# A change to a kernel

A Trainium2 kernel in Tile. Each change is traced through the code before it is run; then its result is given, and at the end why.

## The inputs

From the reference program:

~~~python
kernel_name = 'mk_gnn_resnorm_d1_gnn_r8_42d599'
_drawn_inputs = setup_inputs
def setup_inputs(seed: int=0):
    np.random.seed(seed)
    _w = jnp.asarray
    def _rec_inputs():
        import jax
        import jax.numpy as jnp
        _gk = jax.random.key(seed)
        x = -0.000202 + 1 * jax.random.normal(jax.random.fold_in(_gk, 1), (6250, 128), jnp.float32)
        src = jax.random.randint(jax.random.fold_in(_gk, 2), (100000,), 0, 6250, jnp.int32)
        dst = jnp.minimum((6250 * jax.random.uniform(jax.random.fold_in(_gk, 3), (100000,)) ** 2.0).astype(jnp.int32), 49999)
        _o = jnp.argsort(dst, stable=True)
        src = src[_o]
        dst = dst[_o]
        return (x, src, dst)
    x, src, dst = _rec_inputs()
    def _L0_gnn_setup():
        import jax, jax.numpy as jnp
        import numpy as np
        N_NODES = 6250
        N_EDGES = 100000
        NODE_DIM = 128
        HIDDEN = 256
        def _glorot(key, shape):
            fan_in, fan_out = (shape[0], shape[1])
            lim = np.sqrt(6.0 / (fan_in + fan_out)).astype(np.float32)
            return jax.random.uniform(key, shape, jnp.float32, -lim, lim)
        key = jax.random.key(seed)
        ks = jax.random.split(key, 12)
        node_features = jax.random.normal(ks[0], (N_NODES, NODE_DIM), jnp.float32)
        edge_index = jax.random.randint(ks[1], (2, N_EDGES), 0, N_NODES, jnp.int64)
        return {'node_features': node_features, 'edge_index': edge_index, 'Wm1': _glorot(ks[2], (2 * NODE_DIM, HIDDEN)), 'bm1': jnp.zeros((HIDDEN,), jnp.float32), 'Wm2': _glorot(ks[3], (HIDDEN, HIDDEN)), 'bm2': jnp.zeros((HIDDEN,), jnp.float32), 'Wm3': _glorot(ks[4], (HIDDEN, NODE_DIM)), 'bm3': jnp.zeros((NODE_DIM,), jnp.float32), 'Wn1': _glorot(ks[5], (2 * NODE_DIM, HIDDEN)), 'bn1': jnp.zeros((HIDDEN,), jnp.float32), 'Wn2': _glorot(ks[6], (HIDDEN, NODE_DIM)), 'bn2': jnp.zeros((NODE_DIM,), jnp.float32)}
    _L0_gnn_all = _L0_gnn_setup()
    _L0_gnn_in = {k: v for k, v in _L0_gnn_all.items() if k in ('Wm1', 'bm1', 'Wm2', 'bm2', 'Wm3', 'bm3', 'Wn1', 'bn1', 'Wn2', 'bn2')}
    del _L0_gnn_all
    return {'x': x, 'src': src, 'dst': dst, 'L0_gnn_Wm1': _L0_gnn_in['Wm1'], 'L0_gnn_bm1': _L0_gnn_in['bm1'], 'L0_gnn_Wm2': _L0_gnn_in['Wm2'], 'L0_gnn_bm2': _L0_gnn_in['bm2'], 'L0_gnn_Wm3': _L0_gnn_in['Wm3'], 'L0_gnn_bm3': _L0_gnn_in['bm3'], 'L0_gnn_Wn1': _L0_gnn_in['Wn1'], 'L0_gnn_bn1': _L0_gnn_in['bn1'], 'L0_gnn_Wn2': _L0_gnn_in['Wn2'], 'L0_gnn_bn2': _L0_gnn_in['bn2']}
def setup_inputs(seed=0):
    import zlib
    import numpy as np
    out = dict(_drawn_inputs(seed))
    spreads = {'L0_gnn_bm1': (0.0, 0.79),
     'L0_gnn_bm2': (0.0, 0.382),
     'L0_gnn_bm3': (0.0, 0.382),
     'L0_gnn_bn1': (0.0, 0.1),
     'L0_gnn_bn2': (0.0, 0.1)}
    factors = {}
    for name, (base, spread) in spreads.items():
        noise = np.random.default_rng([zlib.crc32(name.encode()), seed]).standard_normal(out[name].shape)
        drawn = base * np.exp(spread * noise) if base else spread * noise
        out[name] = jnp.asarray(drawn.astype(out[name].dtype))
    for name, factor in factors.items():
        out[name] = (out[name] * factor).astype(out[name].dtype)
    return out
~~~

## The kernel

This version passes the check below.

~~~python
from contextlib import ExitStack
import concourse.bass as bass
import concourse.tile as tile
from concourse import mybir
from concourse.bass import ds
from concourse.masks import make_identity
from concourse._compat import with_exitstack
F32 = mybir.dt.float32
BF16 = mybir.dt.bfloat16
I32 = mybir.dt.int32
AF = mybir.ActivationFunctionType
ALU = mybir.AluOpType
AX = mybir.AxisListType
ENG = mybir.EngineType
PSUM = bass.MemoryType.PSUM
DRAM = bass.MemoryType.DRAM
P = 128
EPS = 1e-5
NONE = 16384
WN = 32
WB = 21
@with_exitstack
def kernel_body(
    ctx: ExitStack,
    tc: tile.TileContext,
    x: bass.AP,
    src: bass.AP,
    dst: bass.AP,
    wm1: bass.AP,
    bm1: bass.AP,
    wm2: bass.AP,
    bm2: bass.AP,
    wm3: bass.AP,
    bm3: bass.AP,
    wn1: bass.AP,
    bn1: bass.AP,
    wn2: bass.AP,
    bn2: bass.AP,
    out: bass.AP,
):
    nc = tc.nc
    N, D = x.shape
    E = src.shape[0]
    H = wm1.shape[1]
    HC = H // P
    GT = 4
    GE = GT * P
    NG = -(-E // GE)
    NGF = E // GE
    LAST = E - NGF * GE
    LT = -(-LAST // P)
    NT = -(-N // P)
    NTF = N // P
    NPAD = NT * P
    NQ = 2 * WN
    R = NG // 2
    assert D == P and HC == 2 and NG == NGF + 1 and NG == 2 * R and R <= P
    assert LT == 2 and N < NONE and GT * WN == P
    assert N - 1 + WB + 1 <= NPAD and 3 * WB + 1 == NQ
    const = ctx.enter_context(tc.tile_pool(name="const", bufs=1))
    dram = ctx.enter_context(tc.tile_pool(name="dram", bufs=1, space=DRAM))
    srcT = const.tile([P, NG, GT], I32, name="srcT")
    dloc = const.tile([P, NG, GT], F32, name="dloc")
    pbase = const.tile([P, NG, 2], F32, name="pbase")
    tilei = const.tile([1, NG * GT], I32, name="tilei")
    morei = const.tile([1, NG], I32, name="morei")
    groups_i = const.tile([1, 1], I32, name="groups_i")
    x_sb = const.tile([P, NT, D], F32, name="x_sb")
    xT = const.tile([P, NT * P], F32, name="xT")
    acc = const.tile([P, HC + 1, NPAD], F32, name="acc")
    atab = dram.tile([NT * P, H], F32, name="atab")
    btab = dram.tile([NPAD, 3, H], BF16, name="btab")
    rtab = dram.tile([NT * P], F32, name="rtab")
    ident = const.tile([P, P], F32, name="ident")
    make_identity(nc, ident)
    ones = const.tile([P, P], F32, name="ones")
    nc.vector.memset(ones, 1.0)
    iota_n = const.tile([P, 1, WN], F32, name="iota_n")
    nc.gpsimd.iota(iota_n, pattern=[[0, 1], [1, WN]], base=0, channel_multiplier=0,
                   allow_small_or_imprecise_dtypes=True)
    nc.vector.memset(iota_n[:, :, WB:], 4.0 * NONE)
    p_i = const.tile([P, 1], I32, name="p_i")
    for h in range(2):
        nc.gpsimd.iota(p_i[h * NQ:(h + 1) * NQ, :], pattern=[[0, 1]], base=0, channel_multiplier=1)
    nc.vector.tensor_scalar(p_i, p_i, 43.0, None, op0=ALU.mult)
    nc.vector.tensor_scalar(p_i, p_i, 7, None, op0=ALU.logical_shift_right)
    iota_p = const.tile([P, 1], F32, name="iota_p")
    past = const.tile([P, 1], F32, name="past")
    nc.vector.tensor_copy(iota_p, p_i)
    nc.vector.tensor_scalar(past, iota_p, float(WB), 4.0 * NONE, op0=ALU.is_ge, op1=ALU.mult)
    nc.vector.tensor_add(iota_p, iota_p, past)
    eps = const.tile([P, 1], F32, name="eps")
    nc.vector.memset(eps, EPS)
    def load_rows(eng, t, edges):
        row = 2 * GE
        full = E // row // 16 * 16
        eng.dma_start(t[:full, :], edges[: full * row].rearrange("(r e) -> r e", e=row))
        for r in range(full, R):
            n = min(row, E - r * row)
            eng.dma_start(t[r:r + 1, :n], edges[r * row:r * row + n].rearrange("(r e) -> r e", r=1))
    w1 = const.tile([P, 2, H], F32, name="w1")
    w2 = const.tile([P, HC, H], F32, name="w2")
    w3 = const.tile([P, HC, D], F32, name="w3")
    b1 = const.tile([P, HC], F32, name="b1")
    b2 = const.tile([P, HC], F32, name="b2")
    nb2 = const.tile([P, 1, H], F32, name="nb2")
    b3 = const.tile([P, 1], F32, name="b3")
    b23 = const.tile([P, 1], F32, name="b23")
    bu1 = const.tile([P, HC], F32, name="bu1")
    bu2 = const.tile([P, 1, D], F32, name="bu2")
    edge = ExitStack()
    ld = edge.enter_context(tc.tile_pool(name="ld", bufs=4, side="right"))
    with tc.tile_pool(name="prep", bufs=1) as prep, tc.tile_pool(
        name="brow", bufs=5
    ) as brow, tc.tile_pool(name="pp", bufs=4, space=PSUM) as pp, tc.tile_pool(
        name="pb", bufs=3, space=PSUM
    ) as pb:
        src_i = prep.tile([R, 2 * GE], I32, name="src_i")
        dst_i = prep.tile([R, 2 * GE], I32, name="dst_i", tag="dst_i")
        tail = E // (2 * GE) // 16 * 16
        nc.vector.memset(src_i[tail:, :], 0)
        nc.vector.memset(dst_i[tail:, :], NONE)
        with tc.high_priority():
            nc.scalar.dma_start(w1, wm1.rearrange("(k p) h -> p k h", p=P))
            load_rows(nc.scalar, dst_i, dst)
            load_rows(nc.gpsimd, src_i, src)
            with nc.allow_non_contiguous_dma(reason="a bias, one value a partition"):
                nc.gpsimd.dma_start(b1, bm1.rearrange("(c p) -> p c", p=P))
                nc.gpsimd.dma_start(b2, bm2.rearrange("(c p) -> p c", p=P))
                nc.gpsimd.dma_start(b3, bm3.rearrange("(c p) -> p c", p=P))
                nc.gpsimd.dma_start(bu1, bn1.rearrange("(c p) -> p c", p=P))
            nc.gpsimd.dma_start(nb2[:, 0, :], bm2.rearrange("(o h) -> o h", o=1).to_broadcast([P, H]))
            nc.gpsimd.dma_start(bu2[:, 0, :], bn2.rearrange("(o h) -> o h", o=1).to_broadcast([P, D]))
            t = 0
            for n in (2, 2, 4, 8, 8, 8, 8, 8):
                n = min(n, NTF - t)
                nc.sync.dma_start(
                    x_sb[:, t:t + n, :],
                    x[t * P:(t + n) * P, :].rearrange("(t p) d -> p t d", p=P),
                )
                t += n
            assert t == NTF
            nc.sync.dma_start(x_sb[:N - NTF * P, NTF, :], x[NTF * P:, :])
        nc.sync.dma_start(w2, wm2.rearrange("(k p) h -> p k h", p=P))
        nc.sync.dma_start(w3, wm3.rearrange("(k p) h -> p k h", p=P))
        nc.vector.memset(xT[:, N:], 0.0)
        PIECE = NPAD // 8
        for c in range(HC + 1):
            for k in range(8):
                nc.gpsimd.memset(acc[:, c, k * PIECE:(k + 1) * PIECE], 0.0)
        dst_f = prep.tile([R, 2, GE], F32, name="dst_f")
        nc.vector.tensor_copy(dst_f.rearrange("r s e -> r (s e)"), dst_i)
        RT = 2 * GT
        RW = RT + 2
        lm = prep.tile([R, RW, 1], F32, name="lm")
        least = lm[:, :RT, 0]
        most = prep.tile([R, RT], F32, name="most")
        real = prep.tile([R, 2, GE], F32, name="real", tag="dst_i")
        nc.vector.tensor_reduce(least, dst_f.rearrange("r s (j e) -> r (s j) e", j=GT), AX.X, ALU.min)
        nc.vector.tensor_scalar_min(least, least, float(N - 1))
        nc.vector.scalar_tensor_tensor(real, dst_f, float(N), dst_f, op0=ALU.is_lt, op1=ALU.mult)
        nc.vector.tensor_reduce(most, real.rearrange("r s (j e) -> r (s j) e", j=GT), AX.X, ALU.max)
        src_f = prep.tile([R, 2, GT, P], F32, name="src_f", tag="dst_i")
        for s in range(2):
            nc.vector.tensor_copy(src_f[:, s].rearrange("r u (h e) -> r u h e", h=2),
                                  src_i[:, s * GE:(s + 1) * GE].rearrange("r (h u e) -> r u h e", h=2, u=GT))
        span_i = prep.tile([R, RT], I32, name="span_i")
        nc.vector.tensor_tensor(most, most, least, op=ALU.max)
        nc.vector.tensor_sub(most, most, least)
        nc.vector.tensor_scalar(span_i, most, 5.0, 0.0, op0=ALU.subtract, op1=ALU.max)
        nc.vector.tensor_scalar(span_i, span_i, 4, None, op0=ALU.logical_shift_right)
        more = prep.tile([R, RT], F32, name="more")
        nc.vector.tensor_copy(more, span_i)
        nc.vector.tensor_reduce(lm[:, RT:, 0], more.rearrange("r (s j) -> r s j", s=2), AX.X, ALU.max)
        order = ExitStack()
        order.enter_context(tc.manual_schedule(engines={ENG.PE}))
        FIRST = 12
        def products(t0, m, k):
            pbt = pb.tile([P, 2, H], F32, name="pbt")
            for a in range(m):
                nc.tensor.matmul(pbt[:, a, :], xT[:, (t0 + a) * P:(t0 + a + 1) * P], w1[:, k, :],
                                 start=True, stop=True)
            return pbt
        def a_table(t0):
            m = min(2, NT - t0)
            pbt = products(t0, m, 0)
            bt = brow.tile([P, 2 * 3 * H], BF16, name="bt")
            rows = bt[:, :2 * 2 * H].bitcast(F32).rearrange("p (t h) -> p t h", t=2)
            if t0 >= FIRST and t0 // 2 % 3:
                nc.vector.tensor_copy(rows[:, :m], pbt[:, :m])
            else:
                nc.scalar.copy(rows[:, :m], pbt[:, :m])
            nc.sync.dma_start(atab[t0 * P:(t0 + m) * P, :].rearrange("(t p) h -> p t h", p=P), rows[:, :m])
        def b_table(t0):
            m = min(2, NT - t0)
            pbt = products(t0, m, 1)
            bt = brow.tile([P, 2 * 3 * H], BF16, name="bt").rearrange("p (t c h) -> p t c h", t=2, c=3)
            rest = brow.tile([P, 2, H], F32, name="rest", bufs=2)
            nc.scalar.copy(bt[:, :m, 0], pbt[:, :m])
            nc.vector.tensor_sub(rest[:, :m], pbt[:, :m], bt[:, :m, 0])
            nc.scalar.copy(bt[:, :m, 1], rest[:, :m])
            nc.vector.tensor_sub(bt[:, :m, 2], rest[:, :m], bt[:, :m, 1])
            nc.scalar.dma_start(btab[t0 * P:(t0 + m) * P].rearrange("(t p) c h -> p t c h", p=P), bt[:, :m])
        def turn(t0):
            m = min(4, NT - t0)
            pt = pp.tile([P, 4, P], F32, name="pt", tag="pp")
            for i in range(m):
                n = min(P, N - (t0 + i) * P)
                nc.tensor.transpose(pt[:, i, :n], x_sb[:n, t0 + i, :], ident[:n, :n])
            w = min(m * P, N - t0 * P)
            nc.scalar.copy(xT[:, t0 * P:t0 * P + w], pt.rearrange("p i n -> p (i n)")[:, :w])
        def a_rows(t0):
            if t0 + 4 < NT:
                turn(t0 + 4)
            for t in range(t0, min(t0 + 4, NT), 2):
                a_table(t)
        turn(0)
        for t0 in range(0, FIRST, 4):
            a_rows(t0)
        def spread_out(k, n):
            diag = prep.tile([R, GT, R], F32, name="diag", bufs=2)
            nc.vector.tensor_tensor(diag[:, :n], ident[:R, :R].rearrange("p (o r) -> p o r", o=1).to_broadcast([R, n, R]),
                                    lm[:, k:k + n].to_broadcast([R, n, R]), op=ALU.mult)
            spread = pp.tile([P, GT, R], F32, name="spread", tag="pp")
            nc.tensor.matmul(spread[:, :n], ones[:R, :], diag[:, :n], start=True, stop=True)
            return spread[:, :n]
        base = prep.tile([P, R, RT], F32, name="base")
        for k in range(2):
            spread = spread_out(k * GT, GT)
            nc.vector.tensor_copy(base[:, :, k * GT:(k + 1) * GT], spread.rearrange("p w r -> p r w"))
        nc.vector.tensor_copy(tilei, base[0:1].rearrange("p r w -> p (r w)"))
        for h in range(2):
            half = slice(h * 2 * WN, (h + 1) * 2 * WN)
            for k in range(2):
                nc.vector.tensor_scalar(pbase[half, :, k].rearrange("p (r s) -> p r s", s=2),
                                        base[half, :, 2 * h + k::GT], iota_p[half], None, op0=ALU.add)
        spread = spread_out(RT, 2)
        more_w = prep.tile([1, NG], F32, name="more_w")
        nc.vector.tensor_copy(more_w.rearrange("p (r w) -> p r w", w=2), spread[0:1].rearrange("p w r -> p r w"))
        nc.vector.tensor_copy(morei, more_w)
        most_more = prep.tile([1, 1], F32, name="most_more")
        nc.vector.tensor_reduce(most_more, more_w[:, :NGF], AX.X, ALU.max)
        nc.vector.tensor_scalar(groups_i, most_more, 1.0, float(NGF), op0=ALU.min, op1=ALU.mult)
        for s in range(2):
            ps = pp.tile([P, GT, R], F32, name="ps", tag="pp")
            pd = pp.tile([P, GT, R], F32, name="pd", tag="pp")
            for j in range(GT):
                nc.tensor.transpose(pd[:, j, :], dst_f[:, s, j * P:(j + 1) * P], ident[:R, :R])
                nc.tensor.transpose(ps[:, j, :], src_f[:, s, j, :], ident[:R, :R])
            nc.vector.tensor_copy(
                srcT.rearrange("p (r s) j -> p s j r", s=2)[:, s], ps)
            nc.vector.tensor_sub(
                dloc.rearrange("p (r s) j -> p s j r", s=2)[:, s], pd,
                base[:, :, s * GT:(s + 1) * GT].rearrange("p r j -> p j r"))
        for t0 in range(FIRST, NT, 4):
            a_rows(t0)
        pb3 = pp.tile([P, 1], F32, name="pb3", tag="pp")
        for c in range(HC):
            nc.tensor.matmul(pb3, w3[:, c, :], b2[:, c:c + 1], start=(c == 0), stop=(c == HC - 1))
        nc.vector.tensor_add(b23, b3, pb3)
        nc.vector.tensor_scalar(nb2, nb2, -1.0, None, op0=ALU.mult)
        for t0 in range(0, NT, 2):
            b_table(t0)
    dst_row = dst.rearrange("(o e) -> o e", o=1)
    late = ctx.enter_context(tc.tile_pool(name="late", bufs=1))
    wu1 = w1
    wu2 = late.tile([P, HC, D], F32, name="wu2")
    nc.sync.dma_start(wu1, wn1.rearrange("(k p) h -> p k h", p=P))
    nc.sync.dma_start(wu2, wn2.rearrange("(k p) h -> p k h", p=P))
    with edge, tc.tile_pool(name="wk", bufs=2) as wk, tc.tile_pool(
        name="p1", bufs=4, space=PSUM
    ) as p1, tc.tile_pool(name="p2", bufs=2, space=PSUM) as p2, tc.tile_pool(
        name="pa", bufs=2, space=PSUM
    ) as pa:
        NH2 = 4
        h2s = [wk.tile([P, GT, H + 1], F32, name=f"h2_{i}", bufs=1) for i in range(NH2)]
        for t in h2s:
            nc.vector.memset(t[:, :, H:], 1.0)
        def fetch(idx, nt, firsts):
            ag = ld.tile([P, GT, H], F32, name="ag", bufs=4)
            for j in range(GT):
                nc.gpsimd.indirect_dma_start(
                    out=ag[:, j, :], out_offset=None, in_=atab[:, :],
                    in_offset=bass.IndirectOffsetOnAxis(ap=idx[:, j:j + 1], axis=0))
            bw = ld.tile([P, 2, H], BF16, name="bw", bufs=4)
            for j, first in enumerate(firsts):
                terms = btab[ds(first, WB + 1)].rearrange("n c h -> (n c) h")
                nc.sync.dma_start(bw[j // 2 * NQ:(j // 2 + 1) * NQ, j % 2, :], terms[:NQ])
            return ag, bw
        def destinations(g, ng):
            db = ld.tile([P, 2, 2 * P], I32, name="db", bufs=2)
            for h in range(2):
                edges = dst_row[:, ds(g * GE, ng * GE)].rearrange("o (s e) -> o s e", s=ng)
                edges = edges[:, :, h * 2 * P:(h + 1) * 2 * P]
                nc.scalar.dma_start(db[h * NQ:(h + 1) * NQ, :ng, :], edges.to_broadcast([NQ, ng, 2 * P]))
            return [db[:, k, :] for k in range(ng)]
        def last_destinations():
            db = ld.tile([P, 2, 2 * P], I32, name="db", bufs=2)
            nc.vector.memset(db, NONE)
            nc.scalar.dma_start(db[:NQ, 0, :LAST], dst_row[:, NGF * GE:].to_broadcast([NQ, LAST]))
            return [db[:, 0, :]]
        def hot(db, pb_cols, dl, nt):
            n = nt * WN
            oht = wk.tile([P, 2, P], BF16, name="oht", bufs=4)
            for k in range(2):
                nc.vector.tensor_scalar(oht[:n, k, :], db[:n, k * P:(k + 1) * P], pb_cols[:n, k:k + 1], None,
                                        op0=ALU.is_equal)
            oh = wk.tile([P, GT, WN], F32, name="oh", bufs=6)
            nc.vector.tensor_tensor(oh[:, :nt, :], iota_n.to_broadcast([P, nt, WN]),
                                    dl.rearrange("p (j o) -> p j o", o=1).to_broadcast([P, nt, WN]),
                                    op=ALU.is_equal)
            return oht, oh
        halves = [slice(h * NQ, (h + 1) * NQ) for h in range(2)]
        def first_layer(groups):
            phs = [[p1.tile([P, HC, 2 * P], F32, name="ph") for _ in range(nt // 2)] for _, _, _, nt in groups]
            for (ag, bw, oht, nt), ph in zip(groups, phs):
                for c in range(HC):
                    for u in range(GT):
                        for h in range(nt // 2):
                            nc.tensor.matmul(ph[h][:, c, u * NQ:(u + 1) * NQ], ag[halves[h], u, c * P:(c + 1) * P],
                                             ident[halves[h], halves[h]], is_transpose=True,
                                             start=(c == 0 and u == 0), stop=False, skip_group_check=True)
            h1s = []
            for (ag, bw, oht, nt), ph in zip(groups, phs):
                for c in range(HC):
                    for k in range(2):
                        for h in range(nt // 2):
                            nc.tensor.matmul(ph[h][:, c, k * P:(k + 1) * P], bw[halves[h], k, c * P:(c + 1) * P],
                                             oht[halves[h], k, :], start=False, stop=True, skip_group_check=True)
                h1 = wk.tile([P, HC, GE], F32, name="h1", bufs=4)
                for c in range(HC):
                    for h in range(nt // 2):
                        nc.scalar.activation(h1[:, c, h * 2 * P:(h + 1) * 2 * P], ph[h][:, c, :], AF.Relu,
                                             bias=b1[:, c:c + 1])
                h1s.append(h1)
            return h1s
        def second_layer(h1, h2, nt):
            for j0 in range(0, nt, 2):
                ph2 = p2.tile([P, 2, H], F32, name="ph2")
                for a in range(2):
                    for c in range(HC):
                        nc.tensor.matmul(ph2[:, a, :], h1[:, c, (j0 + a) * P:(j0 + a + 1) * P],
                                         w2[:, c, :], start=(c == 0), stop=(c == HC - 1))
                nc.vector.tensor_tensor(h2[:, j0:j0 + 2, :H], ph2, nb2.to_broadcast([P, 2, H]), op=ALU.max)
        def sums(oh, h2, nt):
            n = nt * WN
            pg = pa.tile([P, H + 1], F32, name="pg")
            for j in range(nt):
                nc.tensor.matmul(pg[j * WN:(j + 1) * WN, :], oh[:, j, :], h2[:, j, :],
                                 start=True, stop=True, skip_group_check=True)
            part = wk.tile([P, H + 1], F32, name="part")
            nc.scalar.copy(part[:n, :], pg[:n, :])
            return part
        def add_up(groups):
            pts = [pa.tile([P, 2, HC + 1, NQ], F32, name="pt", tag="pg") for _ in range(2)]
            for a, (part, _, nt) in enumerate(groups):
                for c in range(HC + 1):
                    for h in range(nt // 2):
                        rows = part[halves[h], c * P:(c + 1) * P] if c < HC else part[halves[h], H:].to_broadcast([NQ, P])
                        nc.tensor.matmul(pts[h][:, a, c, :], rows, ident[halves[h], halves[h]], is_transpose=True,
                                         start=True, stop=True, skip_group_check=True)
            for a, (_, firsts, _) in enumerate(groups):
                for j, first in enumerate(firsts()):
                    window = acc[:, :, ds(first, WB)]
                    k = j % 2 * WN
                    nc.vector.tensor_add(window, window, pts[j // 2][:, a, :, k:k + WB])
        def load_bases(ap, n, engine):
            return [nc.values_load(
                ap[:, k:k + 1], engines=(engine,), min_val=0, max_val=N - 1,
                skip_runtime_bounds_check_because="the least of a window's destinations, or that "
                "and further windows, held to the nodes") for k in range(n)]
        x2 = x_sb
        def double(t):
            n = min(P, N - t * P)
            nc.vector.scalar_tensor_tensor(x2[:n, t, :], x_sb[:n, t, :], 2.0, bu2[:n, 0, :],
                                           op0=ALU.mult, op1=ALU.add)
        def bases(g, nt, engine):
            return load_bases(tilei[0:1, g * GT:(g + 1) * GT], nt, engine)
        st = {}
        for i in range(R + 4):
            for t in range(2 * i - 4, 2 * i - 2):
                if 0 <= t < NT:
                    double(t)
            if i < R:
                st[i] = []
                full = min(2, NGF - 2 * i)
                dbs = destinations(2 * i, full)
                if full < 2:
                    dbs += last_destinations()
                for g in (2 * i, 2 * i + 1):
                    nt = GT if g < NGF else LT
                    st[i].append(dict(g=g, nt=nt, got=fetch(srcT[:, g, :], nt, bases(g, nt, ENG.SP)), db=dbs.pop(0)))
            pair = st.get(i - 1, [])
            for s in pair:
                g, nt = s["g"], s["nt"]
                s["oht"], s["oh"] = hot(s["db"], pbase[:, g, :], dloc[:, g, :nt], nt)
            ended = st.pop(i - 4, None)
            if ended:
                add_up([(s["part"], lambda s=s: bases(s["g"], s["nt"], ENG.DVE), s["nt"]) for s in ended])
            if pair:
                for s, h1 in zip(pair, first_layer([(*s.pop("got"), s.pop("oht"), s["nt"]) for s in pair])):
                    s["h1"] = h1
            for s in st.get(i - 3, []):
                s["part"] = sums(s["oh"], s["h2"], s["nt"])
            for s in st.get(i - 2, []):
                s["h2"] = h2s[s["g"] % NH2]
                second_layer(s["h1"], s["h2"], s["nt"])
        assert not st
        order.close()
        def further(g, nt):
            more = nc.values_load(
                morei[0:1, ds(g, 1)], min_val=0, max_val=N // 16,
                skip_runtime_bounds_check_because="the difference of two nodes over 16")
            with tc.For_i(0, more, 1):
                for t, by in ((tilei[0:1, ds(g * GT, GT)], float(WB)), (pbase[:, ds(g, 1), :], float(WB)),
                              (dloc[:, ds(g, 1), :], -float(WB))):
                    nc.vector.tensor_scalar(t, t, by, None, op0=ALU.add)
                idx = wk.tile([P, GT], I32, name="idx")
                nc.vector.tensor_copy(idx, srcT[:, ds(g, 1), :].rearrange("p o j -> p (o j)"))
                pbc = wk.tile([P, 2], F32, name="pbc")
                nc.vector.tensor_copy(pbc, pbase[:, ds(g, 1), :].rearrange("p o k -> p (o k)"))
                dl = wk.tile([P, GT], F32, name="dl")
                nc.vector.tensor_copy(dl, dloc[:, ds(g, 1), :].rearrange("p o j -> p (o j)"))
                ti = wk.tile([1, GT], I32, name="ti")
                nc.vector.tensor_scalar_min(ti, tilei[0:1, ds(g * GT, GT)], float(N - 1))
                ag, bw = fetch(idx, nt, load_bases(ti, nt, ENG.SP))
                db, = destinations(g, 1) if nt == GT else last_destinations()
                oht, oh = hot(db, pbc, dl[:, :nt], nt)
                h1, = first_layer([(ag, bw, oht, nt)])
                second_layer(h1, h2s[0], nt)
                add_up([(sums(oh, h2s[0], nt), lambda: load_bases(ti, nt, ENG.DVE), nt)])
        groups = nc.values_load(
            groups_i[0:1, 0:1], min_val=0, max_val=NGF,
            skip_runtime_bounds_check_because="0 or the number of groups, by its computation")
        with tc.For_i(0, groups, 1) as g:
            further(g, GT)
        further(NGF, LT)
    NB = 4 * P
    with tc.tile_pool(name="nd", bufs=2) as nd, tc.tile_pool(name="nr", bufs=1) as nr, tc.tile_pool(
        name="pm", bufs=2, space=PSUM
    ) as pm, tc.tile_pool(name="pu", bufs=4, space=PSUM) as pu, tc.tile_pool(
        name="po", bufs=2, space=PSUM
    ) as po:
        NC = NT * P // P
        rcol = nr.tile([P, NC], F32, name="rcol")
        nc.sync.dma_start(rcol, acc[0:1, HC, :NT * P].rearrange("o (p n) -> o p n", n=NC))
        nc.vector.tensor_scalar_max(rcol, rcol, 1.0)
        nc.vector.reciprocal(rcol, rcol)
        nc.sync.dma_start(rtab.rearrange("(p n) -> p n", n=NC), rcol)
        rrow = rtab.rearrange("(o n) -> o n", o=1)
        for n0 in range(0, N, NB):
            w = min(NB, N - n0)
            nodes = slice(n0, n0 + w)
            rc = nd.tile([P, NB], F32, name="rc", bufs=4)
            nc.sync.dma_start(rc[:, :w], rrow[:, nodes].to_broadcast([P, w]))
            some = nd.tile([P, NB], F32, name="some")
            nc.vector.tensor_scalar_min(some[:, :w], acc[:, HC, nodes], 1.0)
            mean = nd.tile([P, HC, NB], F32, name="mean")
            for c in range(HC):
                nc.vector.tensor_mul(mean[:, c, :w], acc[:, c, nodes], rc[:, :w])
            puts = []
            for c in range(HC):
                put = pu.tile([P, NB], F32, name="put")
                nc.tensor.matmul(put[:, :w], wu1[:, 0, c * P:(c + 1) * P], xT[:, nodes], start=True, stop=False)
                puts.append(put)
            pmt = pm.tile([P, NB], F32, name="pmt")
            for c in range(HC):
                nc.tensor.matmul(pmt[:, :w], w3[:, c, :], mean[:, c, :w], start=(c == 0), stop=(c == HC - 1))
            agg = some
            nc.vector.scalar_tensor_tensor(agg[:, :w], some[:, :w], b23, pmt[:, :w],
                                           op0=ALU.mult, op1=ALU.add)
            u = nd.tile([P, HC, NB], F32, name="u")
            for c in range(HC):
                nc.tensor.matmul(puts[c][:, :w], wu1[:, 1, c * P:(c + 1) * P], agg[:, :w], start=False, stop=True)
                nc.scalar.activation(u[:, c, :w], puts[c][:, :w], AF.Relu, bias=bu1[:, c:c + 1])
            k = -(-w // P)
            r = min(P, w)
            t0 = n0 // P
            pot = po.tile([P, 4, D], F32, name="pot")
            for i in range(k):
                for c in range(HC):
                    nc.tensor.matmul(pot[:r, i, :], u[:, c, i * P:i * P + r], wu2[:, c, :],
                                     start=(c == 0), stop=(c == HC - 1))
            y = nd.tile([P, 4, D], F32, name="y")
            nc.vector.tensor_add(y[:r, :k, :], x2[:r, t0:t0 + k, :], pot[:r, :k, :])
            st = nd.tile([P, 4, 6], F32, name="st")
            mv = nd.tile([P, 4, 2], F32, name="mv")
            for i in range(k):
                nc.vector.bn_stats(st[:r, i, :], y[:r, i, :])
                nc.vector.bn_aggr(mv[:r, i, :], st[:r, i, :])
            sd = nd.tile([P, 4], F32, name="sd")
            nc.scalar.activation(sd[:r, :k], mv[:r, :k, 1], AF.Sqrt, bias=eps[:r])
            rs = nd.tile([P, 4], F32, name="rs")
            nc.vector.reciprocal(rs[:r, :k], sd[:r, :k])
            sh = nd.tile([P, 4], F32, name="sh")
            nc.vector.scalar_tensor_tensor(sh[:r, :k], mv[:r, :k, 0], -1.0, rs[:r, :k],
                                           op0=ALU.mult, op1=ALU.mult)
            o = nd.tile([P, 4, D], F32, name="o")
            for i in range(k):
                nc.scalar.activation(o[:r, i, :], y[:r, i, :], AF.Identity, bias=sh[:r, i:i + 1],
                                     scale=rs[:r, i:i + 1])
            if r == P:
                nc.sync.dma_start(out[nodes, :].rearrange("(t p) d -> p t d", p=P), o[:, :k, :])
            else:
                nc.sync.dma_start(out[nodes, :], o[:r, 0, :])
_INS = ['x', 'src', 'dst', 'L0_gnn_Wm1', 'L0_gnn_bm1', 'L0_gnn_Wm2', 'L0_gnn_bm2', 'L0_gnn_Wm3',
        'L0_gnn_bm3', 'L0_gnn_Wn1', 'L0_gnn_bn1', 'L0_gnn_Wn2', 'L0_gnn_bn2']
_OUTS = [((6250, 128), 'float32')]
def kernel(**inputs):
    import numpy as _np
    import concourse.bacc as _bacc
    import concourse.tile as _tile
    from concourse import mybir as _mybir
    from concourse.bass_utils import run_bass_kernel_spmd as _run
    nc = _bacc.Bacc("TRN2", target_bir_lowering=False, num_devices=1)
    arrays, args = {}, []
    for name in _INS:
        a = _np.ascontiguousarray(inputs[name])
        arrays[f"in_{name}_dram"] = a
        args.append(nc.dram_tensor(f"in_{name}_dram", a.shape, _mybir.dt.from_np(a.dtype), kind="ExternalInput").ap())
    for i, (shape, dtype) in enumerate(_OUTS):
        dt = _mybir.dt.from_np(_np.dtype(dtype))
        args.append(nc.dram_tensor(f"out_{i}_dram", shape, dt, kind="ExternalOutput").ap())
    with _tile.TileContext(nc) as tc:
        kernel_body(tc, *args)
    r = _run(nc, [arrays], core_ids=[0])
    got = tuple(r.results[0][f"out_{i}_dram"] for i in range(len(_OUTS)))
    return got[0]
~~~

## The check

Each version is built for the chip and then run in the instruction-level simulator with its race detector on. The run must end, and the outputs must be finite and agree with the reference within bounds. A version can fail by a data race, a semaphore race, a deadlock, NaN or inf, wrong values, a read of memory that it has not written, or a refusal by the build. The simulator fills memory that was never written with NaN and refuses most reads of bytes that still belong to an earlier tile. Tile gives a tile its slot at its first write; tiles of one tag take their slots in the order in which the code first writes them, while other ready work may be reordered; a deadlock over slots is found when the kernel is built.

## Change 1, to the kernel above

~~~diff
--- before.py
+++ after.py
@@ -299,17 +299,19 @@
             nc.vector.memset(db, NONE)
             nc.scalar.dma_start(db[:NQ, 0, :LAST], dst_row[:, NGF * GE:].to_broadcast([NQ, LAST]))
             return [db[:, 0, :]]
-        def hot(db, pb_cols, dl, nt):
+        def hot_nodes(db, pb_cols, nt):
             n = nt * WN
             oht = wk.tile([P, 2, P], BF16, name="oht", bufs=4)
             for k in range(2):
                 nc.vector.tensor_scalar(oht[:n, k, :], db[:n, k * P:(k + 1) * P], pb_cols[:n, k:k + 1], None,
                                         op0=ALU.is_equal)
+            return oht
+        def hot_edges(dl, nt):
             oh = wk.tile([P, GT, WN], F32, name="oh", bufs=6)
             nc.vector.tensor_tensor(oh[:, :nt, :], iota_n.to_broadcast([P, nt, WN]),
                                     dl.rearrange("p (j o) -> p j o", o=1).to_broadcast([P, nt, WN]),
                                     op=ALU.is_equal)
-            return oht, oh
+            return oh
         halves = [slice(h * NQ, (h + 1) * NQ) for h in range(2)]
         def first_layer(groups):
             phs = [[p1.tile([P, HC, 2 * P], F32, name="ph") for _ in range(nt // 2)] for _, _, _, nt in groups]
@@ -334,7 +336,8 @@
                                              bias=b1[:, c:c + 1])
                 h1s.append(h1)
             return h1s
-        def second_layer(h1, h2, nt):
+        def second_layer(h1, h2, nt, between=()):
+            between = list(between)
             for j0 in range(0, nt, 2):
                 ph2 = p2.tile([P, 2, H], F32, name="ph2")
                 for a in range(2):
@@ -342,6 +345,10 @@
                         nc.tensor.matmul(ph2[:, a, :], h1[:, c, (j0 + a) * P:(j0 + a + 1) * P],
                                          w2[:, c, :], start=(c == 0), stop=(c == HC - 1))
                 nc.vector.tensor_tensor(h2[:, j0:j0 + 2, :H], ph2, nb2.to_broadcast([P, 2, H]), op=ALU.max)
+                if between:
+                    between.pop(0)()
+            for rest in between:
+                rest()
         def sums(oh, h2, nt):
             n = nt * WN
             pg = pa.tile([P, H + 1], F32, name="pg")
@@ -376,35 +383,48 @@
                                            op0=ALU.mult, op1=ALU.add)
         def bases(g, nt, engine):
             return load_bases(tilei[0:1, g * GT:(g + 1) * GT], nt, engine)
+        def pair_nt(i):
+            return [GT if g < NGF else LT for g in (2 * i, 2 * i + 1)]
+        def pair_destinations(i):
+            full = min(2, NGF - 2 * i)
+            return destinations(2 * i, full) + (last_destinations() if full < 2 else [])
+        order.enter_context(tc.manual_schedule(engines={ENG.DVE}))
         st = {}
+        dbs = pair_destinations(0)
         for i in range(R + 4):
-            for t in range(2 * i - 4, 2 * i - 2):
-                if 0 <= t < NT:
-                    double(t)
             if i < R:
                 st[i] = []
-                full = min(2, NGF - 2 * i)
-                dbs = destinations(2 * i, full)
-                if full < 2:
-                    dbs += last_destinations()
-                for g in (2 * i, 2 * i + 1):
-                    nt = GT if g < NGF else LT
-                    st[i].append(dict(g=g, nt=nt, got=fetch(srcT[:, g, :], nt, bases(g, nt, ENG.SP)), db=dbs.pop(0)))
-            pair = st.get(i - 1, [])
-            for s in pair:
-                g, nt = s["g"], s["nt"]
-                s["oht"], s["oh"] = hot(s["db"], pbase[:, g, :], dloc[:, g, :nt], nt)
+                for g, nt, db in zip((2 * i, 2 * i + 1), pair_nt(i), dbs):
+                    st[i].append(dict(g=g, nt=nt, db=db, got=fetch(srcT[:, g, :], nt, bases(g, nt, ENG.SP))))
+                if i + 1 < R:
+                    dbs = pair_destinations(i + 1)
             ended = st.pop(i - 4, None)
             if ended:
                 add_up([(s["part"], lambda s=s: bases(s["g"], s["nt"], ENG.DVE), s["nt"]) for s in ended])
+            pair = st.get(i - 1, [])
             if pair:
-                for s, h1 in zip(pair, first_layer([(*s.pop("got"), s.pop("oht"), s["nt"]) for s in pair])):
+                groups = [(*s.pop("got"), s.pop("oht"), s["nt"]) for s in pair]
+                for s, h1 in zip(pair, first_layer(groups)):
                     s["h1"] = h1
             for s in st.get(i - 3, []):
                 s["part"] = sums(s["oh"], s["h2"], s["nt"])
-            for s in st.get(i - 2, []):
-                s["h2"] = h2s[s["g"] % NH2]
-                second_layer(s["h1"], s["h2"], s["nt"])
+            def nodes_of(s):
+                s["oht"] = hot_nodes(s["db"], pbase[:, s["g"], :], s["nt"])
+            def edges_of(s):
+                s["oh"] = hot_edges(dloc[:, s["g"], :s["nt"]], s["nt"])
+                t = s["g"] - 2
+                if 0 <= t < NT:
+                    double(t)
+            coming = [lambda f=f, s=s: f(s) for f, s in zip(
+                (nodes_of, nodes_of, edges_of, edges_of), (st[i] + st[i] if i < R else []))]
+            before = st.get(i - 2)
+            if before:
+                for a, s in enumerate(before):
+                    s["h2"] = h2s[s["g"] % NH2]
+                    second_layer(s["h1"], s["h2"], s["nt"], coming[2 * a:2 * a + 2])
+            else:
+                for f in coming:
+                    f()
         assert not st
         order.close()
         def further(g, nt):
@@ -425,7 +445,7 @@
                 nc.vector.tensor_scalar_min(ti, tilei[0:1, ds(g * GT, GT)], float(N - 1))
                 ag, bw = fetch(idx, nt, load_bases(ti, nt, ENG.SP))
                 db, = destinations(g, 1) if nt == GT else last_destinations()
-                oht, oh = hot(db, pbc, dl[:, :nt], nt)
+                oht, oh = hot_nodes(db, pbc, nt), hot_edges(dl[:, :nt], nt)
                 h1, = first_layer([(ag, bw, oht, nt)])
                 second_layer(h1, h2s[0], nt)
                 add_up([(sums(oh, h2s[0], nt), lambda: load_bases(ti, nt, ENG.DVE), nt)])
~~~

### Trace

1. The hunks, in order.
 - `hot` is split into `hot_nodes` (tag `oht`, bufs 4; reads `db` and `pbase` columns) and `hot_edges` (tag `oh`, bufs 6; reads `dloc`).
 - `second_layer` gains `between`, callables run after each `nc.vector.tensor_tensor(h2...)`. It touches `ph2` (PSUM tag, bufs 2) and `h2s`.
 - The main loop gains `pair_nt`, `pair_destinations` and `order.enter_context(tc.manual_schedule(engines={ENG.DVE}))`. Destinations are fetched one pair ahead (tag `db`, bufs 2). `double(t)` moves into `edges_of`. One-hots of pair i are made in trip i, between the halves of pair i-2's second layer.
 - `further` calls the two split functions.

2. Constants. E = 100000 and GE = 512 give NGF = 195, LAST = 160, NG = 196, R = 98, LT = 2. N = 6250 gives NT = 49 and NPAD = 6272. The asserts are unchanged and hold.

3. Is `double` still run once for each t? `t = s["g"] - 2` with g from 0 to 195 gives t from -2 to 193, and `if 0 <= t < NT` keeps 0 to 48, once each. `x_sb` is last read in its old form by `turn`, which comes earlier in the code. Closed.

4. Are the callables bound rightly? For i < R, `st[i] + st[i]` zipped with the four functions gives nodes(s0), nodes(s1), edges(s0), edges(s1), with `f=f, s=s` binding early. At i = 0 and 1, `st.get(i - 2)` is None, so the `else` runs all four. At i = 2, `coming[0:2]` goes to the first group and `coming[2:4]` to the second, and each group with nt = 4 has two j0 steps, so all four run. At i = 97 pair 95 is full, so all four run. From i = 98 on `coming` is empty, and pair 97's second group (nt = 2, one step) needs nothing. Closed.

5. Does each consumer find its one-hots? `first_layer` in trip i takes `s.pop("oht")` of pair i-1, set in trip i-1. `sums` takes `oh` of pair i-3, set in trip i-3. `hot_nodes` writes `oht[:n]`, and the last group with n = 64 is read only through `halves[0]`. Values agree with the old code.

6. Slots of `oht` and `oh` with DVE in code order. In trip i `hot_nodes` needs a third and fourth pair of `oht`. Pair i-2's tiles were read by `first_layer` in trip i-1, which PE runs earlier, so two pairs fit in 4 slots. For `oh`, pairs i, i-1 and i-2 are live, 6 tiles; pair i-3's are read by `sums` in trip i, which stands before `second_layer` in PE order. Closed by `bufs=6`.

7. PSUM across PE and DVE, both in code order. In trip i PE runs `add_up` transposes, `first_layer`, `sums`, then `second_layer`. DVE runs window adds, then `h2` maxima with the `between` work. `sums` needs the `pg` slots released by the window adds, which stand earlier on DVE and need only earlier PE work. The second `ph2` use needs a maximum that waits for nothing later, and the interposed `hot_nodes` waits only for `db`. `double` waits on `bu2` and `x_sb`, loaded long before. Closed for the ordinary trips.

8. `db` in ordinary trips. Before the loop, `pair_destinations(0)` writes tile D0 from `nc.scalar.dma_start`. Trip 0 asks for D1, the second slot, and then `hot_nodes` reads D0. Trip 1 asks for D2, which needs D0's slot; D0's readers stand in trip 0. A middle trip, i = 50, asks for D51, which needs D49's slot, last read in trip 49. The first write is a DMA on the ACT queue, not on DVE. No wait points forward.

9. `db` near the end. In trip 96, `if i + 1 < R` is 97 < 98, so `dbs = pair_destinations(97)`. There `full = min(2, 195 - 194)` is 1, so the call is `destinations(194, 1) + last_destinations()`. That makes two `db` tiles: D97a, first written by the scalar DMA, and D97b, first written by `nc.vector.memset(db, NONE)`. Both functions use `name="db", bufs=2`, so they share the same two slots.
 - D97a needs D95's slot. D95 was read by `hot_nodes` in trip 95: free.
 - D97b needs the slot of D96, since tiles of one tag are first written in code order and D97a holds the other.
 - D96 is read only by `nodes_of` of groups 192 and 193. Those calls are in `coming`, run inside `second_layer` of pair 94 in trip 96, after `pair_destinations(97)`.

10. Can the memset be put behind those readers? `hot_nodes` issues `nc.vector.tensor_scalar(oht..., db...)`, on DVE, and the memset is on DVE. With `tc.manual_schedule(engines={ENG.DVE})` entered before the loop, DVE takes its instructions in the written order: memset of D97b, then the trip's window adds and maxima, then the readers of D96. The memset cannot start before D96's slot is released; the release needs `tensor_scalar` instructions that DVE reaches only after the memset. D97a gives no way out, since its own readers stand in trip 97. This is a cycle over slots.

11. Does the earlier version have the same forward wait? It called `last_destinations` in trip 97 before `hot` of pair 96, also with D96 and the first D97 tile live. There only PE was held to written order, so the DVE memset could be scheduled after the `hot` instructions. The new context removes exactly that freedom, which accounts for the earlier pass.

12. Could entering a second `manual_schedule` leave DVE free? The entered set names `ENG.DVE` itself, so whether it joins or replaces the PE set, DVE is held in order until `order.close()`, which follows the loop.

13. `further` after `order.close()`: one `db` tile per call, read by `hot_nodes` in the same body, with arguments `pbc` and `dl[:, :nt]` unchanged. Closed.

14. Weighing. Values, bindings, `oht`, `oh` and PSUM hold. The one fault is the third `db` tile in trip 96, whose first write stands on DVE ahead of the only reads that free its slot. It does not depend on timing and should be met when the build schedules the kernel, before any simulation. The forecast is a slot deadlock.

Verdict before the run: it deadlocks (chance of passing: 4 in 100).

### Result

The version deadlocked.

~~~text
DeadlockException: Deadlock detected!
Tile db_21557 (needed by I-21558, InstMemset from kernel.py::299) is waiting for a slot of tag 'db' (without tag= or offset=, a tile's tag is its name) of pool 'ld' (bufs=2); all of that tag's slots are held by db_21335, db_21554.
Tile pg_21668 (needed by I-21669, InstMatmult from kernel.py::356) is waiting for a slot of tag 'pg' (without tag= or offset=, a tile's tag is its name) of pool 'pa' (bufs=2); all of that tag's slots are held by pt_21560, pt_21561.
If the tiles on a line above must be live at the same time, raise bufs= for their tag or give some of them another tag.
  line 544, in kernel: with _tile.TileContext(nc) as tc:
~~~

## Trying a fix

Steps 9 and 10 found this: `db_21557` is pair 97's second tile, and its `InstMemset` precedes on DVE the reads releasing `db_21335`; `pg_21668` waits behind it for window adds. The first write must leave DVE's written order; GpSimd supplies that without a third slot's 2 KiB per partition.

~~~diff
--- before.py
+++ after.py
@@ -297,5 +297,5 @@
         def last_destinations():
             db = ld.tile([P, 2, 2 * P], I32, name="db", bufs=2)
-            nc.vector.memset(db, NONE)
+            nc.gpsimd.memset(db, NONE)
             nc.scalar.dma_start(db[:NQ, 0, :LAST], dst_row[:, NGF * GE:].to_broadcast([NQ, LAST]))
             return [db[:, 0, :]]
~~~

GpSimd is not held to written order, so DVE can reach the last reads of pair 96's tile while the memset waits for that slot; the scalar DMA then follows the memset. Trips 97 to 101 add no `db` tile, and `further` uses one per call. The new risks are the int32 fill on GpSimd and a second fault hidden in the last trips or the loops. Neither shows in the code, and SBUF use is unchanged, so a pass is expected. Chance of passing: 88 in 100.

The patched version passed the check.

The run confirms that the deadlock is gone and that the later trips and loops add no fault that the check finds; the patched version was not run on a chip. The patch cures the fault. The "must leave DVE's written order" is too strong: a call written after `second_layer` could keep the memset on DVE. Given up: the place of this memset in DVE's written order. The memset runs on GpSimd in `further` too, where `order.close()` had already ended that order.

## Why change 1 failed

The rule that decides the case: when all of its tag's slots are held, a tile waits for a slot until an earlier tile is released, in line with the message. On an engine held to written order, a first write must not stand ahead of the reads there that free its slot. Before the change the memset also came before the reads of pair 96, but only PE was held in order, so DVE could read first.

On a chip. The build stops while the instructions are being ordered, so no program exists and nothing reaches a chip.

The trace in hindsight. The forecast of a slot deadlock was right, and steps 9 and 10 decided it. Step 6 miscounts in its wording: `hot_nodes` in trip i takes the third and fourth tile of `oht`, not "a third and fourth pair", though its conclusion that two pairs fit in 4 slots holds. Step 7 says that `hot_nodes` waits only for `db`; it also needs a slot of `oht`, as step 6 has it. Step 10 puts all of the trip's maxima before the readers of D96; the readers follow the first and the second maximum, and two maxima come after them, which leaves the cycle as it is.

Step 12 left open how a second `manual_schedule` joins the first; the deadlock fits DVE being held. Step 11's account of the earlier pass is an inference from the code, in line with the results. The trace named no second fault, and none showed: the patched version keeps the split one-hots, the early fetch and the DVE order of everything but this memset.

To carry over. When a change holds an engine to written order, count the tiles of each tag in every trip, the odd last one too, and check that no first write on that engine stands before the reads on it that free its slot.
